# A change to a kernel

A Trainium2 kernel in raw Bass for eight cores. Each change is traced through the code before it is run; then its result is given, and at the end why.

## The inputs

From the reference program:

~~~python
kernel_name = 'mk_seq_preln_d1_jaxref_r4_77cb8c'
_drawn_inputs = setup_inputs
def setup_inputs(seed: int=0):
    np.random.seed(seed)
    _w = jnp.asarray
    def _L0_attn_setup():
        import jax, jax.numpy as jnp
        import numpy as np
        BLOCK = 64
        EPS = 1e-06
        def _silu(x):
            return x * jax.nn.sigmoid(x)
        key = jax.random.key(seed)
        k1, k2, k3, k4 = jax.random.split(key, 4)
        embed_dim, hidden_dim = (512, 512)
        b, n, h = (2, 1024, 16)
        x = jax.random.normal(k1, (b, n, embed_dim), dtype=jnp.float32)
        slope_rate = jax.random.uniform(k2, (h, 1, 1), dtype=jnp.float32, minval=0.01, maxval=1.0)
        W_qkvu = jax.random.normal(k3, (4 * hidden_dim, embed_dim), dtype=jnp.float32) / np.sqrt(embed_dim)
        W_out = jax.random.normal(k4, (embed_dim, hidden_dim), dtype=jnp.float32) / np.sqrt(hidden_dim)
        return {'x': x, 'slope_rate': slope_rate, 'W_qkvu': W_qkvu, 'W_out': W_out}
    _L0_attn_in = _L0_attn_setup()
    def _L0_ffn_setup():
        import jax, jax.numpy as jnp
        import numpy as np
        HIDDEN = 512
        INTER = 1408
        B, S = (2, 512)
        def _ternary(key, shape):
            return jax.random.randint(key, shape, -1, 2).astype(jnp.float32)
        key = jax.random.key(seed)
        ks = jax.random.split(key, 7)
        x = jax.random.normal(ks[0], (B, S, HIDDEN), dtype=jnp.float32)
        gate_w = _ternary(ks[1], (INTER, HIDDEN))
        up_w = _ternary(ks[2], (INTER, HIDDEN))
        down_w = _ternary(ks[3], (HIDDEN, INTER))
        gate_s = jax.random.uniform(ks[4], (INTER,), minval=0.01, maxval=0.1, dtype=jnp.float32)
        up_s = jax.random.uniform(ks[5], (INTER,), minval=0.01, maxval=0.1, dtype=jnp.float32)
        down_s = jax.random.uniform(ks[6], (HIDDEN,), minval=0.01, maxval=0.1, dtype=jnp.float32)
        return {'x': x, 'gate_w': gate_w, 'up_w': up_w, 'down_w': down_w, 'gate_s': gate_s, 'up_s': up_s, 'down_s': down_s}
    _L0_ffn_in = _L0_ffn_setup()
    _d = {'L0_attn_x': _L0_attn_in['x'], 'L0_attn_slope_rate': _L0_attn_in['slope_rate'], 'L0_attn_W_qkvu': _L0_attn_in['W_qkvu'], 'L0_attn_W_out': _L0_attn_in['W_out'], 'L0_ffn_gate_w': _L0_ffn_in['gate_w'], 'L0_ffn_up_w': _L0_ffn_in['up_w'], 'L0_ffn_down_w': _L0_ffn_in['down_w'], 'L0_ffn_gate_s': _L0_ffn_in['gate_s'], 'L0_ffn_up_s': _L0_ffn_in['up_s'], 'L0_ffn_down_s': _L0_ffn_in['down_s']}
    _x0 = _d['L0_attn_x']
    _d['L0_attn_x'] = jax.random.normal(jax.random.fold_in(jax.random.key(seed), 1), (4, 1024, 512), dtype=_x0.dtype)
    del _x0
    return _d
def setup_inputs(seed=0):
    import zlib
    import numpy as np
    out = dict(_drawn_inputs(seed))
    spreads = {}
    factors = {}
    for name, (base, spread) in spreads.items():
        noise = np.random.default_rng([zlib.crc32(name.encode()), seed]).standard_normal(out[name].shape)
        drawn = base * np.exp(spread * noise) if base else spread * noise
        out[name] = jnp.asarray(drawn.astype(out[name].dtype))
    for name, factor in factors.items():
        out[name] = (out[name] * factor).astype(out[name].dtype)
    return out
~~~

## The kernel

This version passes the check below. Parts that the changes do not touch are left out, as marked.

~~~python
from contextlib import ExitStack
import concourse.bass as bass
from concourse import mybir
F32 = mybir.dt.float32
F16 = mybir.dt.float16
BF16 = mybir.dt.bfloat16
I32 = mybir.dt.int32
ALU = mybir.AluOpType
ACT = mybir.ActivationFunctionType
AX_X = mybir.AxisListType.X
P = 128
NCORES = 8
B, T, D = 4, 1024, 512
HALVES = NCORES // B
TOK = T // HALVES
H, DH = 16, 32
HPG = P // DH
HG = H // HPG
DC = D // P
FF = 1408
FC = FF // P
C = 128
NT = TOK // C
HALF = TOK // 2
LN_EPS, RMS_EPS = 1e-5, 1e-6
W_UP = 2.0 ** 15
X_UP = 2.0 ** 10
XW_DOWN = 1.0 / (X_UP * W_UP)
QKV_UP = 2.0 ** 10
PROB_DOWN = 2.0 ** -14
# ... lines 31 to 38 left out
RSQRT_SEED = float(0x5F3759DF)
C_IDENT, C_BLOCK, N_CONST = 0, P, 2 * P
C_NEGREL, C_MASK, C_NEGPOS, C_AHEAD, C_BAND, C_INSIDE, C_NEGDIST = (i * P for i in range(7))
N_SETUP = C_NEGDIST + NT
S_TOK, S_FEAT = 0, H
S_GATE, S_UP = S_FEAT + HG, S_FEAT + HG + FC
N_SMALL = S_UP + FC
BLOCKS = {"k": DC, "v": DC, "q": DC, "u": DC, "o": DC, "gate": FC, "up": FC, "down": FC}
PIECES = ([("k0", "k", 0, 2), ("k1", "k", 2, 1), ("k2", "k", 3, 1), ("v0", "v", 0, 2), ("v1", "v", 2, 2)]
# ... lines 48 to 51 left out
PIECE_NO = {p[0]: n for n, p in enumerate(PIECES)}
GROUPS = [("k", ("k0", "k1", "k2")), ("v", ("v0", "v1")), ("q", ("q",)), ("u", ("u",)), ("o", ("o",))]
# ... lines 54 to 57 left out
MATS = tuple(BLOCKS)
# ... lines 59 to 64 left out
    return sum(PIECES[PIECE_NO[p]][3] if per_block(name) else 1 for p in pieces)
RAW_RING = 3
OWN_RAW = ("up2", "down0", "down1")
IN_RING = [("k0", "k1", "k2"), ("v0", "v1")] + [(p[0],) for p in PIECES if p[1] not in "kv" and p[0] not in OWN_RAW]
RING_NO = {p: n for n, ps in enumerate(IN_RING) for p in ps}
# ... lines 70 to 74 left out
GT_AT, WO_AT, RES_AT, X2_AT = 2, 3, 3, 6
# ... lines 76 to 85 left out
def build_program(nc, x_own, x_pre, w_in, w_down_s, small_in, out):
    OUT_TILES = [(t, 0, D) for t in range(NT - 1)] + [(NT - 1, i * D // 2, (i + 1) * D // 2) for i in range(2)]
    with ExitStack() as ctx:
        def sb(name, shape, dt=F32):
            return ctx.enter_context(nc.sbuf_tensor(name, [P] + shape, dt))
        def sem(name):
            return ctx.enter_context(nc.semaphore(name))
# ... lines 93 to 108 left out
        raw = sb("raw", [RAW_RING, PIECE])
        xa = sb("xa", [NT, D])
# ... lines 111 to 116 left out
        att_h = sb("att_h", [FC * TOK])
# ... lines 118 to 122 left out
        flat = {p: parts(*place[p], [n * D]) for p, _, _, n in PIECES}
        def weight(m, s, i):
            p, _, b0, _ = next(x for x in PIECES if x[1] == m and x[2] <= i < x[2] + x[3])
            return flat[p][s][:, (i - b0) * D:(i - b0 + 1) * D]
        xtp, xto = parts(pre_v, 0, [DC, TOK]), parts(xto_region, 0, [DC, TOK])
# ... lines 128 to 133 left out
        x2, xn2 = xa, xb
        p32 = [att_h[:, 0:1024], gate_region[:, 2 * PIECE:2 * PIECE + 1024]]
        probs = parts(att_h, 1024, [HPG, HG, C])
        decay = att_h[:, 3072:5120]
        q_decay = att_h[:, 5120:5632].rearrange("p (g m) -> p g m", g=HG)
        k32 = att_h[:, 0:2048].rearrange("p (n f) -> p n f", n=NT)
        h_t = parts(att_h, 0, [FC, TOK])
        kd_region = sb("kd_region", [2, D])
        kd32 = [kd_region[:, i, :] for i in range(2)]
        state0 = sb("state0", [HG, P])
        state = [state0] + [xa[:, i, :].rearrange("p (g e) -> p g e", g=HG) for i in range(1, NT)]
        o_sb, u_sb = sb("o_sb", [2, D]), sb("u_sb", [NT, D])
# ... lines 146 to 155 stand in the diff
        w_scale = sb("w_scale", [len(GROUPS), 2])
        inv = sb("inv", [FC + 1])
        sc_out = sb("sc_out", [8])
        unit, sc_gate, sc_up, sc_dn = (sb(n, [FC]) for n in ("unit", "sc_gate", "sc_up", "sc_dn"))
        s_pow = sb("s_pow", [2, FC])
        ss_o, rms = sb("ss_o", [NT]), sb("rms", [5, NT])
# ... lines 162 to 167 left out
        bank_of = {}
        ident = cst[:, C_IDENT:C_IDENT + P]
        block_mask = cst[:, C_BLOCK:C_BLOCK + P]
        KINDS = ("xp", "kp", "vp", "xo", "stp", "ko", "qo", "vo", "kt", "sc", "o", "st", "u", "gt", "wo",
                 "x2", "gu", "dn", "fl", "nm")
        pe = {k: sem(f"pe_{k}") for k in KINDS}
        freed = {k: sem(f"{k}_read") for k in KINDS[:-1]}
        freed["nm"] = pw_ready = sem("pw_ready")
        raw_loaded = [sem(f"raw_loaded{i}") for i in range(RAW_RING)]
# ... lines 177 to 196 stand in the diff
        o_copied, r_ready, g_done = sem("o_copied"), sem("r_ready"), sem("g_done")
        silu_done, h_hi, h_lo, final = sem("silu_done"), sem("h_hi"), sem("h_lo"), sem("final")
        STACK_DMAS = 3 * HPG * 16
        def tile(t):
            return slice(t * C, (t + 1) * C)
        def raw_of(n):
            name, _, _, blocks = PIECES[n]
            if name in OWN_RAW:
                return own_raw[name][:, 0:blocks * D]
            at = PIECES[n][2] * D if PIECES[n][1] in "kv" else 0
            return raw[:, RING_NO[name] % RAW_RING, at:at + blocks * D]
        def raw_sem(n):
            name = PIECES[n][0]
            if name in OWN_RAW:
                return own_loaded[OWN_RAW.index(name)], 16
            r = RING_NO[name]
            if r < 2:
                return first_loaded[name], 16
            return raw_loaded[r % RAW_RING], 16 * (r // RAW_RING + (r % RAW_RING == 2))
        def wait_raw(eng, n):
            eng.wait_ge(*raw_sem(n))
# ... lines 218 to 224 stand in the diff
            def load(piece):
# ... lines 226 to 233 stand in the diff
                sp.wait_ge(low, HG)
                for r, s in enumerate(order):
                    for j in range(HPG):
                        sp.dma_start(dst.rearrange("p (g j) t -> p g j t", j=HPG)[r * DH:(r + 1) * DH, :, j, :],
                                     src[s][j * DH:(j + 1) * DH, :, :]).then_inc(done, 16)
# ... lines 239 to 244 stand in the diff
            sp.dma_start(xb[:], rows(x_own, 0, NT)).then_inc(xo_loaded, 16)
            for piece in ("q", "u", "o", "gate0", "up0"):
                load(piece)
            sp.wait_ge(pe["stp"], 1)
# ... lines 249 to 252 left out
            sp.wait_ge(pe["kt"], NT - 1)
            sp.dma_start(xa[:, 0, :], x_own[0:C, :]).then_inc(res_loaded[0], 16)
            load("gate2")
            sp.wait_ge(inter_done, 1)
            sp.wait_ge(state_decayed, 1)
            sp.dma_start(d_row, w_down_s).then_inc(drow_loaded, 16)
            for t in range(1, NT):
                sp.wait_ge(inter_done, t + 1)
                if t + 1 < NT:
                    sp.wait_ge(state_decayed, t + 1)
                sp.dma_start(xa[:, t, :], x_own[tile(t), :]).then_inc(res_loaded[t], 16)
            sp.wait_ge(pe["vo"], NT)
            sp.wait_ge(pe["u"], NT)
# ... lines 266 to 268 left out
            sp.wait_ge(pe["wo"], NT)
            load("down1")
            for n, (t, a, b) in enumerate(OUT_TILES):
                sp.wait_ge(final, n + 1)
                sp.dma_start(out[t * C:(t + 1) * C, a:b], x2[:, t, a:b]).then_inc(stored, 16)
            sp.wait_ge(stored, 16 * len(OUT_TILES))
        @block.tensor
        def _(te):
# ... lines 277 to 290 left out
            def norms(name):
# ... lines 292 to 295 left out
                nc.tensor.matmul(ps[:, 0:n], ones[:], ss[:, g, 0:n], start=True, stop=True).then_inc(pe["nm"], 1)
# ... lines 297 to 320 left out
            def two_tiles(kind, m):
                banks = claim(kind), claim(kind)
                def run(t, term):
                    s, w = term
                    for c in range(DC):
                        piece = next(p[0] for p in PIECES if p[1] == m and p[2] <= c < p[2] + p[3])
                        if w == 0:
                            te.wait_ge(w_hi, PIECE_NO[piece] + 1)
# ... lines 329 to 334 left out
                te.wait_ge(x_hi, 1)
                run(0, TERMS[0])
                te.wait_ge(freed["xp"], 1)
                run(0, TERMS[2])
                te.wait_ge(x_hi, 2)
                run(1, TERMS[0])
                te.wait_ge(freed["xp"], 2)
# ... lines 342 to 382 left out
            def from_state(c):
                ps = claim("o")
                te.wait_ge(q_dec_done, HG)
# ... lines 386 to 410 left out
            def k_transposes(c):
                te.wait_ge(freed["ko"], HG)
# ... lines 413 to 430 left out
            def look(i):
                pieces = LOOKS[i][0]
                te.wait_ge(looked, sum(len(ps) for ps, _ in LOOKS[:i + 1]))
# ... lines 434 to 451 left out
            te.wait_ge(ones_ready, 1)
            keep_warm(WARM_FIRST)
            te.wait_ge(cst_ready, 1)
# ... lines 455 to 551 left out
            def down(i, terms):
                weights_ready(te, f"down{i}")
                _, _, b0, blocks = PIECES[PIECE_NO[f"down{i}"]]
# ... lines 555 to 561 left out
                            last = nc.tensor.matmul(ps[:, a:b], h_t[s][:, c, tile(t)], weight("down", w, c)[:, a:b],
                                                    start=(c == 0 and n == 0), stop=(c == FC - 1 and n == len(terms) - 1),
                                                    skip_group_check=True)
# ... lines 565 to 574 left out
        def _(act):
            copy = lambda dst, src, **k: nc.scalar.activation(dst, src, ACT.Copy, **k)
            def square(name, pieces=None):
                g = GROUP_NO[name]
                for p in pieces or GROUPS[g][1]:
                    n = PIECE_NO[p]
                    _, m, b0, blocks = PIECES[n]
                    wait_raw(act, n)
                    if m == "down":
                        act.wait_ge(pw_ready, GROUP_NO[f"gu{p[-1]}"] + 1)
                    step = 1 if per_block(name) else blocks
                    for b in range(0, blocks, step):
                        cols = slice(b * D, (b + step) * D)
                        col = b0 + b if m == "down" else blocks * scale_no(p) + b if per_block(name) else GROUPS[g][1].index(p)
                        last = nc.scalar.activation(flat[p][1][:, cols].bitcast(BF16), raw_of(n)[:, cols],
                                                    ACT.Square, accum_out=ss[:, g, col:col + 1],
                                                    scale=unit[:, col:col + 1] if m == "down" else 1.0)
                if p == GROUPS[g][1][-1]:
                    last.then_inc(squares, 1)
            def high(p):
                n, g = PIECE_NO[p], GROUP_OF[p]
                _, m, b0, blocks = PIECES[n]
                act.wait_ge(pw_ready, g + 1)
                if m == "down":
                    for b in range(blocks):
                        last = copy(flat[p][0][:, b * D:(b + 1) * D], raw_of(n)[:, b * D:(b + 1) * D],
                                    scale=sc_dn[:, b0 + b:b0 + b + 1])
                else:
                    last = copy(flat[p][0], raw_of(n), scale=w_scale[:, g, scale_no(p):scale_no(p) + 1])
                last.then_inc(w_hi, 1)
            def x_high(kind, dst, t, done, scale, ps):
                act.wait_ge(pe[kind], t + 1)
                copy(dst[0][:, :, tile(t)], ps[:].rearrange("p (c t) -> p c t", c=DC), scale=scale).then_inc(done, 1)
# ... lines 608 to 613 left out
            def v_high(kind, dst, t, n):
                act.wait_ge(pe[kind], t + 1)
                copy(dst[0][:, t, :], bank_of[kind, t][:], scale=QKV_UP * XW_DOWN).then_inc(v_hi, 1)
            def silu_kp(t):
                act.wait_ge(pe["kp"], t + 1)
                nc.scalar.activation(k32[:, t, :], bank_of["kp", t][:], ACT.Silu, scale=SC_K).then_inc(freed["kp"], 1)
            def silu_own(kind, dst, dst_hi, g, scale, inv_, done):
                act.wait_ge(pe[kind], g + 1)
                nc.scalar.activation(dst[:, g, :], bank_of[kind, g][:], ACT.Silu, scale=scale).then_inc(freed[kind], 1)
                act.wait_ge(freed[kind], g + 1)
                copy(dst_hi[:, g, :], dst[:, g, :], scale=inv_).then_inc(done, 1)
            def p_high(c, half):
                act.wait_ge(freed["sc"], 2 * c + half + 1)
# ... lines 627 to 636 stand in the diff
            def o_out(c):
                act.wait_ge(pe["o"], c + 1)
                if c >= 2:
                    act.wait_ge(pe["gt"], c - 1)
                copy(o_sb[:, c % 2, :], bank_of["o", c][:]).then_inc(o_copied, 1)
# ... lines 642 to 679 stand in the diff
            square("q")
            silu_kp(3)
            square("u")
            v_high("vp", v_pre, 0, 0)
            v_high("vp", v_pre, 1, 1)
# ... lines 685 to 694 left out
            act.wait_ge(pe["xp"], NT)
            act.wait_ge(pe["stp"], 1)
            for g in range(HG):
# ... lines 698 to 700 left out
                if g == 2:
                    act.wait_ge(mask_done, 1)
                    square("gu0", ["gate0"])
            act.wait_ge(pe["xo"], NT)
            act.wait_ge(q_decay_ready, 1)
            for g in range(HG):
                silu_own("qo", q_t, q_parts[0], g, SC_Q, IQ, q_hi)
                if g == 1:
                    act.wait_ge(pe["ko"], HG)
# ... lines 710 to 726 left out
            act.wait_ge(pe["qo"], HG)
            square("gu1", ["gate1"])
            for c in range(NT):
# ... lines 730 to 748 left out
                    p_high(c + 1, 1)
                if c < 2:
                    o_out(c)
                if c == 0:
# ... lines 753 to 760 stand in the diff
            def hidden_high(k):
                half, c = STEPS[k]
                act.wait_ge(freed["gu"], k + 1)
                copy(h_t[0][:, c, half * HALF:(half + 1) * HALF], h32[:, k % 2, :]).then_inc(h_hi, 1)
            for k, (half, c) in enumerate(STEPS):
                act.wait_ge(pe["gu"], k + 1)
                if k >= 2:
                    act.wait_ge(freed["gu"], k - 1)
                nc.scalar.activation(silu_g[:, k % 2, :], bank_of["gu", k][:, 0:HALF], ACT.Silu,
                                     scale=sc_gate[:, c:c + 1]).then_inc(silu_done, 1)
                if k == GT_SPLIT_AT:
# ... lines 772 to 780 stand in the diff
                if k in FFN_SQUARES:
                    square(GROUPS[GROUP_OF[FFN_SQUARES[k][0]]][0], FFN_SQUARES[k])
                for piece in FFN_HIGHS.get(k, ()):
                    high(piece)
            hidden_high(2 * FC - 1)
        @block.vector
        def _(dve):
            ts, tt, stt = nc.vector.tensor_scalar, nc.vector.tensor_tensor, nc.vector.scalar_tensor_tensor
            count = [0]
            def link(ins):
                count[0] += 1
                ins.then_inc(chain, 1)
                dve.wait_ge(chain, count[0])
            def linked(ins):
                count[0] += 1
                ins.then_inc(chain, 1)
                n = count[0]
                yield
                dve.wait_ge(chain, n)
            def in_turn(*chains):
                chains = list(chains)
                while chains:
                    chains = [c for c in chains if next(c, "end") != "end"]
            def rsqrt(y, t, vv):
                yield from linked(ts(y.bitcast(I32), vv.bitcast(I32), -0.5, RSQRT_SEED, ALU.mult, ALU.add))
                for _ in range(3):
# ... lines 807 to 824 stand in the diff
                        last = nc.vector.bn_stats(stats[:, t, :], src[:, t, :])
                    yield from linked(last)
                for t in range(t0, t0 + n):
                    last = nc.vector.bn_aggr(mv[:, t, :], stats[:, t, :])
                yield from linked(last)
                vv, t_, y = (ln_y[:, r, t0:t0 + n] for r in range(3))
                yield from linked(ts(vv, mv[:, t0:t0 + n, 1], LN_EPS, None, ALU.add))
                yield from rsqrt(y, t_, vv)
                if between:
                    between()
                for t in range(t0, t0 + n):
                    ts(dst[:, t, :], src[:, t, :], mv[:, t, 0:1], ln_y[:, 2, t:t + 1], ALU.subtract, ALU.mult).then_inc(done, 1)
            def known(ins):
                ins.then_inc(pw_ready, 1)
            def powers(name):
                g = GROUP_NO[name]
                n = n_norms(g)
                m = 2 if name.startswith("gu") else 1
                wide = m + n if m == 2 else 1
                total, scales = norm[:, 0, 0:m], pw[:, g, 0:m]
                dve.wait_ge(pe["nm"], g + 1)
                norm_ps = bank_of["nm", g]
                if m == 2:
                    yield from linked(ts(norm[:, 0, m:wide], norm_ps[:, 0:n], TINY, None, ALU.max))
                    yield from linked(nc.vector.tensor_reduce(total, norm[:, 0, m:wide].rearrange("p (m b) -> p m b", m=m), axis=AX_X, op=ALU.add))
                elif n > 1:
                    yield from linked(nc.vector.tensor_reduce(total, norm_ps[:, 0:n], axis=AX_X, op=ALU.add))
                    yield from linked(ts(total, total, TINY, None, ALU.max))
                else:
                    yield from linked(ts(total, norm_ps[:, 0:1], TINY, None, ALU.max))
                a, b = norm[:, 0, 0:wide], norm[:, 1, 0:wide]
                yield from linked(ts(b.bitcast(I32), a.bitcast(I32), 0.5, HALF_EXPONENT, ALU.mult, ALU.add))
                yield from linked(ts(pw[:, g, 0:wide].bitcast(I32), b.bitcast(I32), EXPONENT, None, ALU.bitwise_and))
                yield from linked(nc.vector.reciprocal(inv[:, 0:m], scales))
                last = ts(w_scale[:, g, 0:m], inv[:, 0:m], W_UP, None, ALU.mult)
                if name in ("k", "v", "u"):
                    known(last)
                else:
                    yield from linked(last)
# ... lines 864 to 866 left out
            def low(p):
                n, g = PIECE_NO[p], GROUP_OF[p]
                _, m, b0, blocks = PIECES[n]
                dve.wait_ge(w_hi, n + 1)
                if m == "down":
                    for b in range(blocks):
                        cols = slice(b * D, (b + 1) * D)
                        last = stt(flat[p][1][:, cols], raw_of(n)[:, cols], sc_dn[:, b0 + b:b0 + b + 1], flat[p][0][:, cols],
                                   ALU.mult, ALU.subtract)
                else:
                    last = stt(flat[p][1], raw_of(n), w_scale[:, g, scale_no(p):scale_no(p) + 1], flat[p][0], ALU.mult, ALU.subtract)
                last.then_inc(w_lo, 1)
# ... lines 879 to 890 left out
            def look(p):
                i = next(i for i, (ps, _) in enumerate(LOOKS) if p in ps)
                n = LOOKS[i][0].index(p)
                dve.wait_ge(*low_done(p))
# ... lines 895 to 903 left out
            def kd_own_made(c):
# ... lines 905 to 907 left out
                tt(kd32[n % 2].rearrange("p (h d) -> p h d", h=H), bank_of["kt", c][:].rearrange("p (h d) -> p h d", h=H),
                   k_decay[:, NT - 1, :].unsqueeze(2).to_broadcast([P, H, DH]), ALU.mult).then_inc(freed["kt"], 1)
# ... lines 910 to 916 left out
            def weigh(c, half):
                if half == 0:
                    dve.wait_ge(pe["sc"], c + 1)
                    if c == 0:
                        dve.wait_ge(mask_done, 1)
# ... lines 922 to 929 left out
            def kv_add(c):
                dve.wait_ge(pe["st"], c + 1)
                dve.wait_ge(state_decayed, c + 1)
                kv = bank_of["st", c][:].rearrange("p (g e) -> p g e", g=HG)
                for j in range(HPG):
                    rows = slice(j * DH, (j + 1) * DH)
                    last = tt(state[c + 1][rows, :, rows], state[c + 1][rows, :, rows], kv[rows, :, rows], ALU.add)
# ... lines 937 to 945 stand in the diff
                dve.wait_ge(freed["u"], c + 1)
                stt(o_sb[:, c % 2, :], u_sb[:, c, :], rms[:, 3, c:c + 1], o_sb[:, c % 2, :], ALU.mult, ALU.mult).then_inc(g_done, 1)
            def residual(t):
                dve.wait_ge(pe["wo"], t + 1)
                dve.wait_ge(res_loaded[t], 16)
                stt(x2[:, t, :], bank_of["wo", t][:], SC_O, x2[:, t, :], ALU.mult, ALU.add).then_inc(freed["wo"], 1)
                dve.wait_ge(freed["wo"], t + 1)
                link(nc.vector.bn_stats(stats[:, t, :], x2[:, t, :]))
            def key_scales():
                dve.wait_ge(tables_ready, 1)
                yield from linked(ts(IK, w_scale[:, GROUP_NO["k"], 0:1], QKV_UP / W_UP, None, ALU.mult))
                yield from linked(ts(SC_K, pw_of("k"), XW_DOWN, None, ALU.mult))
                ts(k_decay[:], k_decay[:], IK, None, ALU.mult).then_inc(k_decay_ready, 1)
            nc.vector.memset(ones[:], 1.0).then_inc(ones_ready, 1)
# ... lines 960 to 996 stand in the diff
                nc.vector.bn_stats(stats[:, t, :], xb[:, t, :])
            low("v0")
            low("v1")
            for t in range(2, NT):
                last = nc.vector.bn_stats(stats[:, t, :], xb[:, t, :])
# ... lines 1002 to 1008 left out
            in_turn(powers("u"))
            v_low("vp", v_pre, 2, 2)
            x_low("xo", xto, 2, x_hi, 6, X_UP, bank_of["xo", 2])
            x_low("xo", xto, 3, x_hi, 7, X_UP, bank_of["xo", 3])
            low("q")
# ... lines 1014 to 1019 stand in the diff
            link(ts(SIGMA_R, norm[:, 2, 1:2], XW_DOWN * G_UP, None, ALU.mult))
            link(stt(SIGMA2, norm[:, 2, 1:2], 1.0 / D, norm[:, 2, 1:2], ALU.mult, ALU.mult))
            low("u")
            for s, at in enumerate((S_GATE, S_UP)):
                link(ts(s_pow[:, s, :].bitcast(I32), small[:, at:at + FC].bitcast(I32), MAGNITUDE, None, ALU.bitwise_and))
# ... lines 1025 to 1050 left out
            for c in range(1, NT):
# ... lines 1052 to 1062 left out
                if c == 1:
                    p_low(c, 1)
                    low("up0")
                    look("up0")
            x_low("gt", gt, 1, g_hi, 1, 1.0, bank_of["gt", 1])
            residual(0)
# ... lines 1069 to 1075 stand in the diff
            x_low("x2", x2t, 1, x2_hi, 1, X_UP, bank_of["x2", 1])
            low("gate1")
            look("gate1")
            in_turn(gates(3), gate_up_scales(2))
            gated(3)
            residual(2)
            def hidden_low(k):
# ... lines 1083 to 1085 left out
                tt(h_t[1][:, c, tok], h32[:, k % 2, :], h_t[0][:, c, tok], ALU.subtract).then_inc(h_lo, 1)
            for k, (half, c) in enumerate(STEPS):
# ... lines 1088 to 1094 left out
                for piece in FFN_LOOKS.get(k, ()):
                    low(piece)
                    look(piece)
                if k >= 1:
                    hidden_low(k - 1)
                if k == GT_SPLIT_AT:
# ... lines 1101 to 1107 stand in the diff
                if k == DOWN_POWERS_AT:
                    in_turn(powers("down"))
                    link(ts(sc_dn[:], unit[:], w_scale[:, GROUP_NO["down"], 0:1], None, ALU.mult))
                    dve.wait_ge(drow_loaded, 16)
                    known(ts(d_row, d_row, pw_of("down"), 1.0 / (H_UP * W_UP), ALU.mult, ALU.mult))
# ... lines 1113 to 1119 left out
            for n, (t, a, b) in enumerate(OUT_TILES):
# ... lines 1121 to 1124 left out
                tt(y, bank_of["dn", n][:, a:b], d_row[:, a:b], ALU.mult).then_inc(freed["dn"], 1)
                dve.wait_ge(freed["dn"], n + 1)
                tt(x2[:, t, a:b], x2[:, t, a:b], y, ALU.add).then_inc(final, 1)
        @block.gpsimd
        def _(pool):
            mul = lambda out_, a, b: nc.gpsimd.tensor_tensor(out_, a, b, ALU.mult)
            iota = lambda at, pattern, n, base, per_row: nc.gpsimd.iota(
                setup[:, at:at + n], pattern=pattern, base=base, channel_multiplier=per_row, allow_small_or_imprecise_dtypes=True)
            iota(C_AHEAD, [[1, P]], P, 0, -1).then_inc(grids_ready, 1)
# ... lines 1134 to 1147 stand in the diff
                sub(kd[1][:, n % NT, :], kd32[n % 2], kd[0][:, n % NT, :]).then_inc(kd_lo, 1)
            def p_low(c):
                pool.wait_ge(p_hi, 2 * c + 2)
                sub(probs[1][:, 2:4].rearrange("p a g m -> p (a g m)"), p32[1],
                    probs[0][:, 2:4].rearrange("p a g m -> p (a g m)")).then_inc(p_lo[1], 1)
            def kd_made(t):
                pool.wait_ge(freed["kp"], t + 1)
                if t >= 2:
# ... lines 1156 to 1161 stand in the diff
            pool.wait_ge(xn_ready, 2 * NT)
            kd_low(0)
            kd_made(2)
            kd_low(1)
            kd_made(3)
            kd_low(2)
            kd_low(3)
            pool.wait_ge(decay_ready, 1)
# ... lines 1170 to 1172 left out
            last.then_inc(mask_done, 1)
            pool.wait_ge(q_decay_ready, 1)
            for g in range(HG):
                pool.wait_ge(q_lo, g + 1)
                q = q_t[:, g, :].rearrange("p (n m) -> p n m", n=NT)
                mul(q, q, q_decay[:, g, :].unsqueeze(1).to_broadcast([P, NT, C])).then_inc(q_dec_done, 1)
            def state_decay(c):
                if c == 0:
                    pool.wait_ge(pe["kt"], NT - 1)
                    pool.wait_ge(k_lo, HG)
                    pool.wait_ge(state_ready, 1)
                else:
                    pool.wait_ge(freed["st"], c)
                mul(state[c + 1][:], state[c][:], chunk_decay[:].unsqueeze(2).to_broadcast([P, HG, P])).then_inc(state_decayed, 1)
            kd_low(NT)
# ... lines 1188 to 1194 stand in the diff
                pool.wait_ge(pool_chain, steps_done[0])
            def gates(c):
                pool.wait_ge(freed["o"], c + 1)
                ts = nc.gpsimd.tensor_scalar
                vv, t, y, r, half = (rms[:, k, c:c + 1] for k in range(5))
# ... lines 1200 to 1215 left out
def kernel(L0_attn_x, L0_attn_slope_rate, L0_attn_W_qkvu, L0_attn_W_out, L0_ffn_gate_w, L0_ffn_up_w, L0_ffn_down_w,
# ... lines 1217 to 1219 left out
    from concourse.bass_utils import run_bass_kernel_spmd
    def feature_rows(w):
        w = np.asarray(w)
        return w.T.reshape(-1, P, w.shape[0]).transpose(1, 0, 2)
    def flat(w):
# ... lines 1225 to 1235 stand in the diff
    small[:, S_TOK:S_TOK + H] = slope
    small[:, S_FEAT:S_FEAT + HG] = np.repeat(slope.reshape(HG, HPG).T, DH, axis=0)
    small[:, S_GATE:S_GATE + FC] = np.asarray(L0_ffn_gate_s).reshape(FC, P).T
    small[:, S_UP:S_UP + FC] = np.asarray(L0_ffn_up_s).reshape(FC, P).T
    arrays["small_in"] = small
    in_maps = []
    for core in range(NCORES):
        b, half = divmod(core, HALVES)
        own = np.ascontiguousarray(x[b, half * TOK:(half + 1) * TOK])
        pre = np.ascontiguousarray(x[b, :TOK]) if half else np.zeros((TOK, D), x.dtype)
        in_maps.append({"x_own": own, "x_pre": pre, **arrays})
    nc = bacc.Bacc("TRN2", target_bir_lowering=False, num_devices=NCORES)
# ... lines 1248 to 1253 stand in the diff
~~~

## The check

Each version is built for the chip and then run in the instruction-level simulator with its race detector on. The run must end, and the outputs must be finite and agree with the reference within bounds. A version can fail by a data race, a semaphore race, a deadlock, NaN or inf, wrong values, a read of memory that it has not written, or a refusal by the build. The simulator fills memory that was never written with NaN and refuses most reads of bytes that still belong to an earlier tile.

## Change 1, to the kernel above

~~~diff
--- before.py
+++ after.py
@@ -146,10 +146,10 @@
         silu_g, h32 = (kd_region[:, i, :].rearrange("p (n t) -> p n t", n=2) for i in range(2))
         d_row = state0[:].rearrange("p g e -> p (g e)")
         cst, small = sb("cst", [N_CONST]), sb("small", [N_SMALL])
-        ones, warm = sb("ones", [P]), sb("warm", [1])
+        ones = sb("ones", [P])
         setup = gate_region[:, 2 * PIECE:2 * PIECE + N_SETUP]
         k_decay, chunk_decay = sb("k_decay", [NT, H]), sb("chunk_decay", [HG])
-        stats, mv, ln_y, ln2 = sb("stats", [NT, 6]), sb("mv", [NT, 2]), sb("ln_y", [3, NT]), sb("ln2", [5, NT])
+        stats, mv, ln_y = sb("stats", [NT, 6]), sb("mv", [NT, 2]), sb("ln_y", [3, NT])
         ss = sb("ss", [len(GROUPS), FC])
         norm = sb("norm", [3, FC + 1])
         pw = sb("pw", [len(GROUPS), 10])
@@ -177,20 +177,20 @@
         first_loaded = {p: sem(f"{p}_loaded") for ps in IN_RING[:2] for p in ps}
         xp_loaded = [sem("xp_loaded0"), sem("xp_loaded1")]
         xo_loaded, small_loaded = sem("xo_loaded"), sem("small_loaded")
-        grids_ready, cst_ready, decay_args = sem("grids_ready"), sem("cst_ready"), sem("decay_args")
+        grids_ready, cst_ready, setup_ready = sem("grids_ready"), sem("cst_ready"), sem("setup_ready")
         res_loaded = [sem(f"res_loaded{t}") for t in range(NT)]
         drow_loaded = sem("drow_loaded")
         own_loaded = [sem(f"{p}_loaded") for p in OWN_RAW]
         k_stacked, q_stacked, stored = sem("k_stacked"), sem("q_stacked"), sem("stored")
-        ones_ready, args_ready, tables_ready, mask_done = sem("ones_ready"), sem("args_ready"), sem("tables_ready"), sem("mask_done")
-        decay_ready, q_decay_ready = sem("decay_ready"), sem("q_decay_ready")
+        ones_ready, tables_ready, mask_done = sem("ones_ready"), sem("tables_ready"), sem("mask_done")
+        decay_ready, q_table_ready, q_decay_ready = sem("decay_ready"), sem("q_table_ready"), sem("q_decay_ready")
         squares = sem("squares")
-        w_hi, w_lo = sem("w_hi"), sem("w_lo")
+        w_hi, w_lo, k0_low = sem("w_hi"), sem("w_lo"), sem("k0_low")
         looked = sem("looked")
         chain, pool_chain = sem("chain"), sem("pool_chain")
         xn_ready, xn2_ready, x_hi, x2_hi, g_hi = sem("xn_ready"), sem("xn2_ready"), sem("x_hi"), sem("x2_hi"), sem("g_hi")
         kd_done, kd_hi, kd_lo, v_hi = sem("kd_done"), sem("kd_hi"), sem("kd_lo"), sem("v_hi")
-        norm2_ready, pre_norm_ready, own_grids = sem("norm2_ready"), sem("pre_norm_ready"), sem("own_grids")
+        own_grids = sem("own_grids")
         k_hi, k_lo, q_hi, q_lo = sem("k_hi"), sem("k_lo"), sem("q_hi"), sem("q_lo")
         p_hi, p_lo, p_used = sem("p_hi"), [sem("p_lo0"), sem("p_lo1")], sem("p_used")
         k_decay_ready, q_dec_done, inter_done, state_decayed, state_ready = sem("k_decay_ready"), sem("q_dec_done"), sem("inter_done"), sem("state_decayed"), sem("state_ready")
@@ -218,7 +218,7 @@
         def weights_ready(eng, piece):
             eng.wait_ge(*low_done(piece))
         def low_done(piece):
-            return w_lo, PIECE_NO[piece] + 1
+            return (k0_low, 1) if piece == "k0" else (w_lo, PIECE_NO[piece])
         block = ctx.enter_context(nc.Block())
         @block.sync
         def _(sp):
@@ -226,8 +226,9 @@
                 n = PIECE_NO[piece]
                 _, m, b0, blocks = PIECES[n]
                 if piece in RING_NO and RING_NO[piece] >= RAW_RING:
-                    sp.wait_ge(*low_done(IN_RING[RING_NO[piece] - RAW_RING][-1]))
-                sp.dma_start(raw_of(n), w_in[m][:, b0 * D:(b0 + blocks) * D]).then_inc(raw_sem(n)[0], 16)
+                    for earlier in IN_RING[RING_NO[piece] - RAW_RING]:
+                        sp.wait_ge(*low_done(earlier))
+                sp.dma_start(raw_of(n), w_in[piece]).then_inc(raw_sem(n)[0], 16)
             def rows(x, t0, n):
                 return x[t0 * C:(t0 + n) * C, :].rearrange("(t p) f -> p t f", p=P)
             def stack(src, dst, order, done, low):
@@ -239,6 +240,7 @@
             sp.dma_start(xa[:, 0:2, :], rows(x_pre, 0, 2)).then_inc(xp_loaded[0], 16)
             for piece in ("k0", "k1", "k2"):
                 load(piece)
+            sp.dma_start(small[:], small_in).then_inc(small_loaded, 16)
             sp.dma_start(xa[:, 2:4, :], rows(x_pre, 2, 2)).then_inc(xp_loaded[1], 16)
             load("v0")
             load("v1")
@@ -627,10 +629,6 @@
                 if c >= 1:
                     act.wait_ge(p_used if half == 0 else pe["o"], c)
                 copy(probs[0][:, 2 * half:2 * half + 2].rearrange("p a g m -> p (a g m)"), p32[half]).then_inc(p_hi, 1)
-            def second_normed(t):
-                act.wait_ge(norm2_ready, t + 1)
-                nc.scalar.activation(xn2[:, t, :], x2[:, t, :], ACT.Identity, bias=ln2[:, 4, t:t + 1],
-                                     scale=ln2[:, 2, t:t + 1]).then_inc(xn2_ready, 1)
             def u_out(c):
                 act.wait_ge(pe["u"], c + 1)
                 copy(u_sb[:, c, :], bank_of["u", c][:]).then_inc(freed["u"], 1)
@@ -642,38 +640,41 @@
                 act.wait_ge(o_copied, c + 1)
                 nc.scalar.activation(bank_of["o", c][:], o_sb[:, c % 2, :], ACT.Square,
                                      accum_out=ss_o[:, c:c + 1]).then_inc(freed["o"], 1)
-            def pre_normed(t):
-                act.wait_ge(pre_norm_ready, t + 1)
-                nc.scalar.activation(xa[:, t, :], xa[:, t, :], ACT.Identity, bias=ln2[:, 4, t:t + 1],
-                                     scale=ln2[:, 2, t:t + 1]).then_inc(xn_ready, 1)
-            act.dma_start(small[:], small_in).then_inc(small_loaded, 16)
-            act.wait_ge(args_ready, 1)
-            nc.scalar.activation(k_decay[:], k_decay[:], ACT.Exp)
-            nc.scalar.activation(chunk_decay[:], chunk_decay[:], ACT.Exp)
-            nc.scalar.activation(q_decay, q_decay, ACT.Exp).then_inc(tables_ready, 1)
-            act.wait_ge(decay_args, 1)
-            nc.scalar.activation(decay, decay, ACT.Exp).then_inc(decay_ready, 1)
-            square("k", ["k0"])
-            pre_normed(0)
-            pre_normed(1)
-            square("k", ["k1", "k2"])
-            act.wait_ge(ones_ready, 1)
-            nc.scalar.activation(warm[:], ones[:, 0:1], ACT.Silu)
+            slope_tok, slope_feat = small[:, S_TOK:S_TOK + H], small[:, S_FEAT:S_FEAT + HG]
+            def decay_heads(heads):
+                for h in heads:
+                    g, j = divmod(h, HPG)
+                    at = (j * HG + g) * C
+                    last = nc.scalar.activation(decay[:, at:at + C], setup[:, C_NEGREL:C_NEGREL + C], ACT.Exp,
+                                                scale=slope_tok[:, h:h + 1])
+                return last
+            square("k", ["k0", "k1"])
+            act.wait_ge(small_loaded, 16)
+            act.wait_ge(own_grids, 2)
+            for n in range(NT):
+                nc.scalar.activation(k_decay[:, n, :], slope_tok, ACT.Exp, scale=setup[:, C_NEGDIST + n:C_NEGDIST + n + 1])
+            nc.scalar.activation(chunk_decay[:], slope_feat, ACT.Exp, scale=-float(C)).then_inc(tables_ready, 1)
+            square("k", ["k2"])
             x_high("xp", xtp, 0, x_hi, X_UP, bank_of["xp", 0])
             for piece in ("k0", "k1", "k2"):
                 high(piece)
             x_high("xp", xtp, 1, x_hi, X_UP, bank_of["xp", 1])
             square("v", ["v0"])
             square("v", ["v1"])
-            pre_normed(2)
+            act.wait_ge(setup_ready, 1)
+            decay_heads(range(H // 2))
+            x_high("xp", xtp, 2, x_hi, X_UP, bank_of["xp", 2])
+            x_high("xp", xtp, 3, x_hi, X_UP, bank_of["xp", 3])
+            decay_heads(range(H // 2, H)).then_inc(decay_ready, 1)
+            for g in range(HG):
+                last = nc.scalar.activation(q_decay[:, g, :], setup[:, C_NEGPOS:C_NEGPOS + C], ACT.Exp, scale=slope_feat[:, g:g + 1])
+            last.then_inc(q_table_ready, 1)
+            high("v0")
+            high("v1")
+            act.wait_ge(*low_done("k0"))
             act.wait_ge(k_decay_ready, 1)
             silu_kp(0)
-            x_high("xp", xtp, 2, x_hi, X_UP, bank_of["xp", 2])
             silu_kp(1)
-            pre_normed(3)
-            x_high("xp", xtp, 3, x_hi, X_UP, bank_of["xp", 3])
-            high("v0")
-            high("v1")
             silu_kp(2)
             kd_high(0)
             kd_high(1)
@@ -753,8 +754,6 @@
                     square("gu1", ["up1"])
             act.wait_ge(pe["o"], NT)
             act.wait_ge(inter_done, NT)
-            second_normed(0)
-            second_normed(1)
             x_high("x2", x2t, 0, x2_hi, X_UP, bank_of["x2", 0])
             x_high("x2", x2t, 1, x2_hi, X_UP, bank_of["x2", 1])
             square("gu2", ["up2"])
@@ -772,9 +771,6 @@
                     x_high("gt", gt, 3, g_hi, 1.0, bank_of["gt", 3])
                 if k >= 1:
                     hidden_high(k - 1)
-                if k == RES_AT:
-                    second_normed(2)
-                    second_normed(3)
                 if k == X2_AT:
                     x_high("x2", x2t, 2, x2_hi, X_UP, bank_of["x2", 2])
                     x_high("x2", x2t, 3, x2_hi, X_UP, bank_of["x2", 3])
@@ -807,18 +803,6 @@
                     yield from linked(tt(t, y, y, ALU.mult))
                     yield from linked(stt(t, t, -0.5, vv, ALU.mult, ALU.mult))
                     yield from linked(stt(y, t, 1.5, y, ALU.add, ALU.mult))
-            def rsqrt_column(y, t, vv, half):
-                yield from linked(ts(half, vv, -0.5, None, ALU.mult))
-                yield from linked(ts(y.bitcast(I32), vv.bitcast(I32), -0.5, RSQRT_SEED, ALU.mult, ALU.add))
-                for _ in range(3):
-                    yield from linked(ts(t, y, y, half, ALU.mult, ALU.mult))
-                    yield from linked(ts(y, t, 1.5, y, ALU.add, ALU.mult))
-            def scale_and_shift(t, done):
-                yield from linked(nc.vector.bn_aggr(mv[:, t, :], stats[:, t, :]))
-                vv, t_, y, half, shift = (ln2[:, r, t:t + 1] for r in range(5))
-                yield from linked(ts(vv, mv[:, t, 1:2], LN_EPS, None, ALU.add))
-                yield from rsqrt_column(y, t_, vv, half)
-                ts(shift, mv[:, t, 0:1], y, -1.0, ALU.mult, ALU.mult).then_inc(done, 1)
             def layer_norm(src, dst, t0, n, done, measured=False, between=None):
                 if not measured:
                     for t in range(t0, t0 + n):
@@ -937,9 +921,9 @@
                 last.then_inc(freed["st"], 1)
             def gates(c):
                 dve.wait_ge(freed["o"], c + 1)
-                vv, t, y, r, half = (rms[:, k, c:c + 1] for k in range(5))
+                vv, t, y, r = (rms[:, k, c:c + 1] for k in range(4))
                 yield from linked(ts(vv, ss_o[:, c:c + 1], SIGMA2, RMS_EPS, ALU.mult, ALU.add))
-                yield from rsqrt_column(y, t, vv, half)
+                yield from rsqrt(y, t, vv)
                 ts(r, y, SIGMA_R, None, ALU.mult).then_inc(r_ready, 1)
             def gated(c):
                 dve.wait_ge(r_ready, c + 1)
@@ -960,37 +944,25 @@
             grid = lambda at: setup[:, at:at + P]
             dve.wait_ge(grids_ready, 1)
             ts(grid(C_NEGREL), grid(C_AHEAD), 0.0, -1.0, ALU.max, ALU.mult)
-            link(ts(grid(C_MASK), grid(C_AHEAD), 0.0, PROB_DOWN, ALU.is_ge, ALU.mult))
+            ts(grid(C_MASK), grid(C_AHEAD), 0.0, PROB_DOWN, ALU.is_ge, ALU.mult).then_inc(setup_ready, 1)
             dve.wait_ge(grids_ready, 2)
             link(ts(grid(C_INSIDE), grid(C_BAND), -0.5, None, ALU.is_gt))
             stt(block_mask, grid(C_BAND), DH - 0.5, grid(C_INSIDE), ALU.is_lt, ALU.mult)
             ts(ident, grid(C_AHEAD), 0.0, None, ALU.is_equal).then_inc(cst_ready, 1)
-            slope_tok = small[:, S_TOK:S_TOK + H]
-            dve.wait_ge(small_loaded, 16)
-            for j in range(HPG):
-                last = tt(decay[:, j * 512:(j + 1) * 512].rearrange("p (g m) -> p g m", g=HG),
-                          slope_tok.rearrange("p (g j) -> p j g", j=HPG)[:, j, :].unsqueeze(2).to_broadcast([P, HG, C]),
-                          grid(C_NEGREL).unsqueeze(1).to_broadcast([P, HG, C]), ALU.mult)
-            last.then_inc(decay_args, 1)
-            def pre_stats(t):
-                link(nc.vector.bn_stats(stats[:, t, :], xa[:, t, :]))
             dve.wait_ge(xp_loaded[0], 16)
-            pre_stats(0)
-            pre_stats(1)
-            in_turn(scale_and_shift(0, pre_norm_ready), scale_and_shift(1, pre_norm_ready))
+            in_turn(layer_norm(xa, xa, 0, 2, xn_ready))
             in_turn(powers("k"))
             x_low("xp", xtp, 0, x_hi, 0, X_UP, bank_of["xp", 0])
-            low("k0")
             dve.wait_ge(xp_loaded[1], 16)
-            pre_stats(2)
+            for t in range(2, NT):
+                last = nc.vector.bn_stats(stats[:, t, :], xa[:, t, :])
+            link(last)
             x_low("xp", xtp, 1, x_hi, 1, X_UP, bank_of["xp", 1])
-            in_turn(scale_and_shift(2, pre_norm_ready), key_scales())
             low("k1")
             low("k2")
-            pre_stats(3)
+            in_turn(layer_norm(xa, xa, 2, 2, xn_ready, True), key_scales())
+            in_turn(powers("v"))
             x_low("xp", xtp, 2, x_hi, 2, X_UP, bank_of["xp", 2])
-            in_turn(scale_and_shift(3, pre_norm_ready))
-            in_turn(powers("v"))
             x_low("xp", xtp, 3, x_hi, 3, X_UP, bank_of["xp", 3])
             dve.wait_ge(xo_loaded, 16)
             for t in range(2):
@@ -1014,6 +986,7 @@
             v_low("vp", v_pre, 3, 3)
             link(ts(IQ, w_scale[:, GROUP_NO["q"], 0:1], QKV_UP / W_UP, None, ALU.mult))
             link(ts(F_Q, IQ, O_UP / QKV_UP ** 3, None, ALU.mult))
+            dve.wait_ge(q_table_ready, 1)
             ts(q_decay, q_decay, F_Q, None, ALU.mult).then_inc(q_decay_ready, 1)
             link(tt(norm[:, 2, 0:1], pw_of("q"), pw_of("k"), ALU.mult))
             link(stt(norm[:, 2, 1:2], norm[:, 2, 0:1], 1.0 / O_UP, pw_of("v"), ALU.mult, ALU.mult))
@@ -1069,7 +1042,7 @@
             gated(2)
             residual(1)
             dve.wait_ge(inter_done, NT)
-            in_turn(scale_and_shift(0, norm2_ready), scale_and_shift(1, norm2_ready))
+            in_turn(layer_norm(x2, xn2, 0, 2, xn2_ready, True))
             read_look(0)
             x_low("gt", gt, 2, g_hi, 2, 1.0, bank_of["gt", 2])
             x_low("x2", x2t, 0, x2_hi, 0, X_UP, bank_of["x2", 0])
@@ -1101,7 +1074,7 @@
                     x_low("gt", gt, 3, g_hi, 3, 1.0, bank_of["gt", 3])
                 if k == RES_AT:
                     residual(3)
-                    in_turn(scale_and_shift(2, norm2_ready), scale_and_shift(3, norm2_ready))
+                    in_turn(layer_norm(x2, xn2, 2, 2, xn2_ready, True))
                 if k == X2_AT:
                     x_low("x2", x2t, 2, x2_hi, 2, X_UP, bank_of["x2", 2])
                     x_low("x2", x2t, 3, x2_hi, 3, X_UP, bank_of["x2", 3])
@@ -1134,14 +1107,6 @@
             iota(C_BAND, [[-DH, HPG], [0, DH]], P, 0, 1).then_inc(grids_ready, 1)
             iota(C_NEGDIST, [[C, NT]], NT, 1 - TOK, 1).then_inc(own_grids, 1)
             iota(C_NEGPOS, [[-1, P]], P, -1, 0).then_inc(own_grids, 1)
-            pool.wait_ge(own_grids, 2)
-            pool.wait_ge(small_loaded, 16)
-            slope_tok, slope_feat = small[:, S_TOK:S_TOK + H], small[:, S_FEAT:S_FEAT + HG]
-            mul(k_decay[:], slope_tok.unsqueeze(1).to_broadcast([P, NT, H]),
-                setup[:, C_NEGDIST:C_NEGDIST + NT].unsqueeze(2).to_broadcast([P, NT, H]))
-            nc.gpsimd.tensor_scalar(chunk_decay[:], slope_feat, -float(C), 1.0, ALU.mult, ALU.mult)
-            mul(q_decay, slope_feat.unsqueeze(2).to_broadcast([P, HG, C]),
-                setup[:, C_NEGPOS:C_NEGPOS + C].unsqueeze(1).to_broadcast([P, HG, C])).then_inc(args_ready, 1)
             sub = lambda out_, a, b: nc.gpsimd.tensor_tensor(out_, a, b, ALU.subtract)
             def kd_low(n):
                 pool.wait_ge(kd_hi, n + 1)
@@ -1156,6 +1121,12 @@
                     pool.wait_ge(kd_lo, t - 1)
                 mul(kd32[t % 2].rearrange("p (h d) -> p h d", h=H), k32[:, t, :].rearrange("p (h d) -> p h d", h=H),
                     k_decay[:, t, :].unsqueeze(2).to_broadcast([P, H, DH])).then_inc(kd_done, 1)
+            scaled = att_h[:, 0:2 * D]
+            pool.wait_ge(pw_ready, 1)
+            nc.gpsimd.tensor_scalar(scaled, raw_of(PIECE_NO["k0"]), w_scale[:, 0, 0:1], 1.0, ALU.mult, ALU.mult).then_inc(pool_chain, 1)
+            pool.wait_ge(pool_chain, 1)
+            pool.wait_ge(w_hi, PIECE_NO["k0"] + 1)
+            sub(flat["k0"][1], scaled, flat["k0"][0]).then_inc(k0_low, 1)
             pool.wait_ge(k_decay_ready, 1)
             kd_made(0)
             kd_made(1)
@@ -1188,7 +1159,7 @@
             kd_low(NT + 1)
             kd_low(NT + 2)
             state_decay(0)
-            steps_done = [0]
+            steps_done = [1]
             def link(ins):
                 steps_done[0] += 1
                 ins.then_inc(pool_chain, 1)
@@ -1225,11 +1196,12 @@
         return np.ascontiguousarray(w).reshape(P, -1)
     x = np.asarray(L0_attn_x)
     w_qkvu = np.asarray(L0_attn_W_qkvu)
-    arrays = {f"w_{m}": flat(feature_rows(w_qkvu[i * D:(i + 1) * D])) for i, m in enumerate("qkvu")}
-    arrays["w_o"] = flat(feature_rows(L0_attn_W_out))
+    whole = {m: flat(feature_rows(w_qkvu[i * D:(i + 1) * D])) for i, m in enumerate("qkvu")}
+    whole["o"] = flat(feature_rows(L0_attn_W_out))
     for m, w in (("gate", L0_ffn_gate_w), ("up", L0_ffn_up_w)):
-        arrays[f"w_{m}"] = flat(feature_rows(w).reshape(P, DC, FC, P).transpose(0, 2, 1, 3))
-    arrays["w_down"] = flat(feature_rows(L0_ffn_down_w))
+        whole[m] = flat(feature_rows(w).reshape(P, DC, FC, P).transpose(0, 2, 1, 3))
+    whole["down"] = flat(feature_rows(L0_ffn_down_w))
+    arrays = {f"w_{p}": np.ascontiguousarray(whole[m][:, b0 * D:(b0 + n) * D]) for p, m, b0, n in PIECES}
     arrays["down_s"] = np.ascontiguousarray(np.broadcast_to(np.asarray(L0_ffn_down_s), (P, D)))
     slope = np.asarray(L0_attn_slope_rate).reshape(H)
     small = np.zeros((P, N_SMALL), x.dtype)
@@ -1248,6 +1220,6 @@
     aps = {n: nc.dram_tensor(n, a.shape, mybir.dt.from_np(a.dtype), kind="ExternalInput").ap()
            for n, a in in_maps[0].items()}
     out = nc.dram_tensor("out", (TOK, D), F32, kind="ExternalOutput").ap()
-    build_program(nc, aps["x_own"], aps["x_pre"], {m: aps[f"w_{m}"] for m in MATS}, aps["down_s"], aps["small_in"], out)
+    build_program(nc, aps["x_own"], aps["x_pre"], {p[0]: aps[f"w_{p[0]}"] for p in PIECES}, aps["down_s"], aps["small_in"], out)
     r = run_bass_kernel_spmd(nc, in_maps, core_ids=list(range(NCORES)))
     return np.stack([np.asarray(r.results[i]["out"]) for i in range(NCORES)]).reshape(B, T, D)
~~~

### Trace

1. Hunks in order.
- Allocations: `warm` and `ln2` go.
- Semaphores: `decay_args`, `args_ready`, `norm2_ready`, `pre_norm_ready` go; `setup_ready`, `q_table_ready`, `k0_low` come.
- `low_done`: `k0` has its own semaphore, others wait `w_lo >= PIECE_NO`.
- SP: `load` reads `w_in[piece]` and waits on every earlier piece of a slot; `small` is loaded by SP.
- ACT: the `decay` table comes from per-head Exp with pointer scales; `pre_normed` and `second_normed` go; v highs move ahead of `silu_kp(0)`.
- DVE: `rsqrt_column` and `scale_and_shift` go; `layer_norm` normalises `xa` and `x2`; `low("k0")` leaves; `powers("v")` precedes `x_low` of tile 2; a `q_table_ready` wait is added.
- Pool: table arguments go; `k0`'s low part goes through `scaled` in `att_h`; `steps_done` starts at 1.
- Host: one array per piece.

2. Does the `w_lo` count still match? DVE now runs `low("k1")`, `low("k2")`, `low("v0")`, `low("v1")`, `low("q")`, `low("u")`. `k1` is piece 1 and makes `w_lo` 1; `k2` makes 2; `v1`, piece 4, makes 4. `low_done` asks 1, 2 and 4. Late pieces keep the same offset. `w_hi` still counts `k0` first, so `dve.wait_ge(w_hi, n + 1)` asks 2 for `k1`, which is right.

3. Raw slots. `IN_RING` index 3 is `u`, which reuses slot 0 of `k0,k1,k2`. The loop waits `k0_low >= 1`, `w_lo >= 1`, `w_lo >= 2`. Pool's read of raw `k0` ends before `k0_low`, because `sub` waits for `scaled` through `pool_chain`. ACT's reads precede `w_hi`, which the low steps wait for. The slot is free when it is loaded again.

4. Pool's low part. `scaled = att_h[:, 0:2 * D]` is 1024 columns, and `k0` has 2 blocks, so shapes agree. Is raw `k0` present? `pw_ready >= 1` comes from `known(last)` in `powers("k")`, behind `pe["nm"]`, behind the squares, and ACT ran `wait_raw` on `k0`. The counted instruction is the one that writes `w_scale[:, 0, 0:1]`. The high part is covered by `w_hi >= 1`. All operands are in SBUF, as the Trainium skill's PSUM page requires of GpSimd. The skill's GPSIMD page warns that consecutive Pool instructions are not a barrier between cores; here `pool.wait_ge(pool_chain, 1)` stands between them. `link` then counts 2 first, matching `steps_done = [1]`.

5. Does `scaled` collide with another use of `att_h`? `k32[:, 0, :]` is columns 0:512 and `k32[:, 1, :]` 512:1024, exactly these bytes. ACT writes them in `silu_kp(0)` and `silu_kp(1)`, but before that stands `act.wait_ge(*low_done("k0"))`, which is `k0_low >= 1`. `p32[0]` comes later still. Decay (3072:5120) and `q_decay` (5120:5632) are disjoint. The suspicion is closed by that wait.

6. `small`: the waits on DVE and Pool are removed, yet DVE later reads `small[:, at:at + FC]` for `s_pow`. ACT waits `small_loaded >= 16` and then issues the Exp carrying `tables_ready`; DVE waits `tables_ready` inside `key_scales`, before `s_pow`. The load is ordered by that chain. Pool's `chunk_decay` read follows `k_decay_ready`, which follows `tables_ready`.

7. Table values. `k_decay[:, n, :]` is Exp(slope × column n of `C_NEGDIST`), the old product. `chunk_decay` uses the immediate -128. For head 5, g=1, j=1, `at` = (4+1)*128 = 640, equal to the old j*512 + g*128. Head 15 ends at 2048. `q_decay` uses `slope_feat[:, g]` against `C_NEGPOS`. Writers: `own_grids >= 2` covers both iotas; `setup_ready` sits on the mask instruction, after `C_NEGREL` on the strict FIFO vector queue. The dropped link joined nothing dependent, since the next instruction reads `C_BAND`. DVE scales `q_decay` after `q_table_ready`; Pool's mask work waits `decay_ready`, behind ACT's `setup_ready` wait.

8. Does `p32[1]` overwrite `setup` too early? It is written by `weigh`, which for c = 0 waits `mask_done`. ACT issues the `q_decay` reads after the decay heads, but DVE waits `q_table_ready` before it scales `q_decay`, ahead of the attention work. The last reader is therefore ordered.

9. Layer norm on `xa`. For tiles 0 and 1, `bn_stats` are linked before `bn_aggr`. For tiles 2 and 3 the explicit `link(last)` precedes `measured=True`. The final instruction is in place with identical patterns and increments `xn_ready` per tile: 1, 2, 3, 4 from one engine. ACT no longer writes `xa` here.

10. Layer norm on `x2`: `residual(t)` links `bn_stats`, so stats are present. `xn2` is `xb`, formerly written by ACT after `pe["o"]` and `inter_done`. DVE has `dve.wait_ge(inter_done, NT)` directly before, though not `pe["o"]`. Lines 128 to 133, which could alias `xb`, are left out, so a further reader cannot be established. Tiles 2 and 3 come later, behind `residual(3)`.

11. Wait cycle at the start? ACT: squares k, tables, `x_high` 0, highs k, `x_high` 1, squares v, heads, `x_high` 2 and 3, highs v. DVE: norm 0-1, powers k, `x_low` 0, `x_low` 1, lows k1 and k2, norm 2-3, powers v, `x_low` 2. `x_low` 1 needs `x_hi` 2; lows need `w_hi` 3; both come before ACT blocks on tile 2. `x_high` 2 needs `xn_ready` 3, which DVE gives before `powers("v")`. That leaves powers v, needing TensorE's norm matmul. If TensorE put the third k projection, which needs `x_low` 2, before `norms("v")`, a cycle would form; lines 455 to 551 are left out. The printed lines show no cycle.

12. `gates`: `rsqrt(y, t, vv)` is the same iteration on one column, every step linked; `r` is row 3, still read by `gated`.

13. Host: `whole[m][:, b0 * D:(b0 + n) * D]` has the shape of `raw_of`, and names `w_k0` and so on match the dictionary. Semaphores drop by one.

14. Weighing: the riskiest new access is Pool's use of `att_h[:, 0:1024]`, closed by ACT's `k0_low` wait. The residual risk is TensorE's unseen order around `powers("v")` and the unseen aliases of `xb`. A pass is expected.

Verdict before the run: it passes the check (chance of passing: 80 in 100).

### Result

The version passed the check. It also gave the right result on a Trainium2 chip.

## Why change 1 passed

A near version failed with a data race:

~~~text
RaceCondition: Single-core race (core 0)
WRITE(raw) without proper synchronization with prior op READ(raw) which is Pool instruction #10, but this WRITE is only synchronized with Pool instructions through #9. The current op is SDMA packets on HWDGE queue of SP (qSPDynamicHW) engines 0,1,2,3,4,5,6,7,8,9,10,11,12,13,14,15 (#10 on engine 0).
[cut]
~~~

From that version to this one:

~~~diff
--- before.py
+++ after.py
@@ -227,5 +227,6 @@
                 _, m, b0, blocks = PIECES[n]
                 if piece in RING_NO and RING_NO[piece] >= RAW_RING:
-                    sp.wait_ge(*low_done(IN_RING[RING_NO[piece] - RAW_RING][-1]))
+                    for earlier in IN_RING[RING_NO[piece] - RAW_RING]:
+                        sp.wait_ge(*low_done(earlier))
                 sp.dma_start(raw_of(n), w_in[piece]).then_inc(raw_sem(n)[0], 16)
             def rows(x, t0, n):
~~~

The place that could most easily break is the reuse of raw slot 0. `IN_RING[0]` is `("k0", "k1", "k2")` and index 3 is `("u",)`, so loading `u` overwrites raw `k0`.

Before this change DVE made all three low parts, in order, on one counter, so waiting for the last, `k2`, also covered `k0`. The change moves `k0`'s low part to Pool, which signals `k0_low`. DVE's `w_lo` says nothing about Pool's read of raw `k0`.

Pool reads raw `k0` in `nc.gpsimd.tensor_scalar(scaled, raw_of(PIECE_NO["k0"]), ...)`. The passing version waits for every piece of the slot: `for earlier in IN_RING[RING_NO[piece] - RAW_RING]:` gives `k0_low >= 1`, `w_lo >= 1`, `w_lo >= 2`. `k0_low` is raised by the `sub`, which runs after the wait on that instruction's `pool_chain` increment, so the read has finished.

The near version waits only for `[-1]`, `w_lo >= 2`. Its message names an unsynchronized SP DMA write to `raw` after a read by Pool instruction #10, ordered only through #9. The message prints neither piece, but in the printed Pool code only that `tensor_scalar` reads `raw`. The loop is the only difference, and the one wait on Pool that it adds is `k0_low >= 1` before the load of `u`. The rule, that a wait on one engine's counter does not order another engine's read which the counting engine has not waited for, itself or through a chain of waits, comes from the code and the message.

The trace in hindsight. The forecast was right. Step 3 decided it: it recounted the three waits for `k0`, `k1`, `k2` and found Pool's read closed by `k0_low`, exactly what the near run tests. Steps 4 and 5 close the other side, the `scaled` bytes in `att_h`.

Step 11 lists ACT's order loosely: `square("k", ["k2"])` follows the tables, and the second half of the decay heads follows `x_high` of tile 3. Neither move adds a wait on DVE, so its argument stands.

Steps 10 and 11 left doubts on left-out lines, the aliases of `xb` and TensorE's order around the norm matmul for `v`. The pass shows no race or deadlock there in the simulator; the chip run gave the right result.

To carry over. When one piece's last read of a shared buffer slot moves to another engine with its own semaphore, check that the wait before the slot is refilled covers every reader's semaphore, not only the last piece's counter.
